# A change to a kernel

A Trainium2 kernel in Tile. Each change is traced through the code before it is run; then its result is given, and at the end why.

## The inputs

From the reference program:

~~~python
kernel_name = 'mk_hybrid_d1_jaxref_r4_ea9ce1'
~~~

The reference program's inputs, by name, type and shape:

~~~text
L0_attn_a_x: float32 [4, 1024, 512]
L0_attn_a_in_proj_w: float32 [2192, 512]
L0_attn_a_conv_w: float32 [1152, 4]
L0_attn_a_conv_b: float32 [1152]
L0_attn_a_dt_bias: float32 [16]
L0_attn_a_A_log: float32 [16]
L0_attn_a_D: float32 [16]
L0_attn_a_norm_w: float32 [1024]
L0_attn_a_out_proj_w: float32 [512, 1024]
L0_attn_b_in_proj_w: float32 [512, 2368]
L0_attn_b_conv_w: float32 [1280, 4]
L0_attn_b_conv_b: float32 [1280]
L0_attn_b_A_log: float32 [64]
L0_attn_b_D: float32 [64]
L0_attn_b_dt_bias: float32 [64]
L0_attn_b_norm_w: float32 [1024]
L0_attn_b_out_proj_w: float32 [1024, 512]
L0_ffn_in_gamma: float32 [512]
L0_ffn_in_beta: float32 [512]
L0_ffn_agg_w: float32 [512, 512]
L0_ffn_agg_b: float32 [512]
L0_ffn_pn_gamma: float32 [512]
L0_ffn_pn_beta: float32 [512]
L0_ffn_d1_w: float32 [512, 2048]
L0_ffn_d1_b: float32 [2048]
L0_ffn_d2_w: float32 [2048, 512]
L0_ffn_d2_b: float32 [512]
L0_ffn_bc_w: float32 [512, 512]
L0_ffn_bc_b: float32 [512]
L0_ffn_gate_w: float32 [512, 512]
L0_ffn_gate_b: float32 [512]
L0_ffn_out_gamma: float32 [512]
L0_ffn_out_beta: float32 [512]
~~~

## The kernel

This version passes the check below. Parts that the changes do not touch are left out, as marked.

~~~python
from contextlib import ExitStack
import concourse.bass as bass
import concourse.tile as tile
from concourse import mybir
from concourse.masks import make_identity
from concourse._compat import with_exitstack
F32 = mybir.dt.float32
BF16 = mybir.dt.bfloat16
F16 = mybir.dt.float16
AF = mybir.ActivationFunctionType
ALU = mybir.AluOpType
PSUM = bass.MemoryType.PSUM
P = 128
GC = 2
GT = GC * P
D = 512
KD = D // P
E = 1024
KE = E // P
FF = 2048
KF = FF // P
TAPS = 4
HIST = TAPS - 1
A_MIN = -200.0
A_SCALE = 2.0**-40
A_LOG_MAX = 88.0
A_ROUND = 1.5 * 2.0**15
LO_SCALE = 2.0**10
LOG_TERMS = [0.24393907, 0.21398561, 0.28620207, 0.3999871, 0.6666668, 2.0]
MASKED = -(2.0**15)
class Mixer:
    def __init__(self, name, heads, state, c_at, mup_z, mup_conv, eps, norm_after_gate):
        self.name = name
        self.heads = heads
        self.head = E // heads
        self.state = state
        self.mup_z = mup_z
        self.mup_conv = mup_conv
        self.eps = eps
        self.norm_after_gate = norm_after_gate
        self.conv = E + 2 * state
        self.tiles = self.conv // P
        self.z0 = 0
        self.h0 = E
        self.bc0 = 2 * E
        self.dt0 = E + self.conv
        self.cols = self.dt0 + heads
        self.c_tile, self.c_part = c_at
MIX_A = Mixer("a", 16, 64, (KE, 64), 1.0, 1.0, 1e-6, True)
MIX_B = Mixer("b", 64, 128, (KE + 1, 0), 0.25, 0.5, 1e-5, False)
# ... lines 51 to 88 left out
):
    nc = tc.nc
    NB, S, _ = x.shape
    NCH = S // P
    NT = NB * NCH
    const = ctx.enter_context(tc.tile_pool(name="const", bufs=1))
    xp = ctx.enter_context(tc.tile_pool(name="xp", bufs=6, reuse_waits="tile"))
    dr = ctx.enter_context(tc.tile_pool(name="dr", bufs=1, space=bass.MemoryType.DRAM))
    wts = ctx.enter_context(tc.tile_pool(name="wts", bufs=1))
    pp = ctx.enter_context(tc.tile_pool(name="pp", bufs=2, reuse_waits="tile"))
# ... lines 99 to 101 left out
    for part in ("a", "b"):
        streams.append([dr.tile([P, D], F32, tag=f"x{part}{i}", name=f"x{part}{i}") for i in range(NT)])
    streams.append([out_rows[i] for i in range(NT)])
    def load_x(src, i, name):
        t = xp.tile([P, D], F32, tag="x", name=name)
        nc.sync.dma_start(t, src[i])
        return t
    def load_big(tag, shape, src, name, parts):
        t = wts.tile(shape, F32, tag=tag, name=name)
        v = src.rearrange("(k p) n -> p k n", p=P)
        for i, (k0, k1, n0, n1) in enumerate(parts):
            eng = nc.sync if i % 2 == 0 else nc.gpsimd
            eng.dma_start(t[:, k0:k1, n0:n1], v[:, k0:k1, n0:n1])
        return t
    first_x = [load_x(x_rows, i, f"x_first{i}") for i in range(GC)]
    ident = const.tile([P, P], F32, tag="ident", name="ident")
    make_identity(nc, ident)
    ones = const.tile([P, P], F32, tag="ones", name="ones")
    nc.vector.memset(ones, 1.0)
    le = const.tile([P, P], F32, tag="le", name="le")
    nc.gpsimd.affine_select(
        out=le, in_=ones, compare_op=ALU.is_ge, fill=0.0, base=0, pattern=[[1, P]], channel_multiplier=-1
    )
    gt = const.tile([P, P], F32, tag="gt", name="gt")
    nc.gpsimd.affine_select(
        out=gt, in_=ones, compare_op=ALU.is_gt, fill=0.0, base=0, pattern=[[-1, P]], channel_multiplier=1
    )
    later = const.tile([P, P], BF16, tag="later", name="later")
    nc.vector.tensor_scalar(later, le, 1.0, -MASKED, ALU.subtract, ALU.mult)
    ident16 = const.tile([P, P], BF16, tag="ident16", name="ident16")
    nc.vector.tensor_copy(ident16, ident)
    neg_half = const.tile([P, 1], F32, tag="neg_half", name="neg_half")
    nc.vector.memset(neg_half, -0.5)
    def rsqrt(v):
        nc.gpsimd.tensor_tensor(v, v, neg_half[: v.shape[0]], ALU.pow)
    def layer_stats(pool, src, eps, tag, name, out=None):
        n = src.shape[0]
        st = pool.tile([P, 6], F32, tag=f"st_{tag}", name=f"st_{name}")
        nc.vector.bn_stats(st[:n], src)
        mv = pool.tile([P, 2], F32, tag=f"mv_{tag}", name=f"mv_{name}") if out is None else out
        nc.vector.bn_aggr(mv[:n], st[:n])
        nc.vector.tensor_scalar_add(mv[:n, 1:2], mv[:n, 1:2], eps)
        rsqrt(mv[:n, 1:2])
        return mv[:n]
    def normalize(dst, src, mv):
        nc.vector.tensor_scalar(dst, src, mv[:, 0:1], mv[:, 1:2], ALU.subtract, ALU.mult)
    def mixer(m, in_w, conv_w, conv_b, dt_bias, A_log, Dv, norm_w, out_w, src, dst, first, stats, last_step=None):
        NH, HD, N = m.heads, m.head, m.state
        HB = 4
        HT = P // HD
        HALF = NH // 2
        CT = max(HD, 32)
        CG = P // CT
        HC = CT // HD
        HW = 2 * HC - 1
        TS = NH // 16
        HP = max(NH, 32)
        LB = 4
        SH = P // N
        SW = E // SH
        NE = 2 * NH + NH // SH
        def state_at(half):
            return (slice(half * N, half * N + N), slice(0, 512)) if SH == 2 else (slice(0, N), slice(half * 512, half * 512 + 512))
        stack = ExitStack()
        with stack:
            wk = stack.enter_context(tc.tile_pool(name=f"wk_{m.name}", bufs=1, reuse_waits="tile"))
            sm = stack.enter_context(tc.tile_pool(name=f"sm_{m.name}", bufs=2, reuse_waits="tile"))
            p_mm = stack.enter_context(tc.tile_pool(name=f"mm_{m.name}", bufs=7, space=PSUM))
            p_y = stack.enter_context(tc.tile_pool(name=f"y_{m.name}", bufs=1, space=PSUM))
            dram = stack.enter_context(tc.tile_pool(name=f"cs_{m.name}", bufs=2, space=bass.MemoryType.DRAM))
            def mm(name):
                return p_mm.tile([P, 512], F32, tag="mm", name=name)
# ... lines 174 to 177 left out
            cw = wk.tile([P, m.tiles, TAPS], F32, tag="cw", name=f"cw_{m.name}")
            nc.sync.dma_start(cw, conv_w)
            cb = wk.tile([P, m.tiles], F32, tag="cb", name=f"cb_{m.name}")
            nc.sync.dma_start(cb, conv_b)
            nw = wk.tile([P, KE], F32, tag="nw", name=f"nw_{m.name}")
            nc.sync.dma_start(nw, norm_w)
            dtb = wk.tile([P, NH], F32, tag="dtb", name=f"dtb_{m.name}")
            nc.sync.dma_start(dtb, dt_bias.partition_broadcast(P))
            Ab = wk.tile([P, NH], F32, tag="Ab", name=f"Ab_{m.name}")
            nc.sync.dma_start(Ab, A_log.partition_broadcast(P))
            Dc = wk.tile([P, KE], F32, tag="Dc", name=f"Dc_{m.name}")
            d_heads = Dv.rearrange("(e h) -> h e", h=HT)
            for h in range(HT):
                nc.sync.dma_start(
                    Dc[h * HD : (h + 1) * HD, :], d_heads[h : h + 1, :].to_broadcast([HD, KE])
                )
            w_out = load_big("w2", [P, KE, D], out_w, f"w_out_{m.name}", [(0, KE, 0, D)])
            nc.vector.tensor_scalar_mul(cw, cw, 0.5 * m.mup_conv)
            nc.vector.tensor_scalar_mul(cb, cb, 0.5)
            nc.vector.tensor_scalar_min(Ab, Ab, A_LOG_MAX)
            nc.scalar.activation(Ab, Ab, AF.Exp)
            nc.vector.tensor_scalar_mul(Ab, Ab, -A_SCALE)
            for e in range(KE):
                nc.vector.tensor_scalar_mul(w_out[:, e, :], w_out[:, e, :], nw[:, e : e + 1])
            hdts = [
                wk.tile([P, NH // HC, HW, HD], F32, tag=f"hdt{i}", name=f"hdt_{m.name}_{i}") for i in range(2)
            ]
            if HC > 1:
                for t in hdts:
                    nc.gpsimd.memset(t, 0.0)
            eye = ident.rearrange("p (r w) -> p r w", w=32)
            flags = wk.tile([P, 2 * HB + 3], F32, tag="flags", name=f"flags_{m.name}")
            for i, at in enumerate(
                [slice(2 + h + 10 * lo, 7 + h + 10 * lo, 4) for lo in (0, 1) for h in range(HB)]
                + [slice(10 * lo, 10 * lo + 2) for lo in (0, 1)]
                + [slice(20, 21)]
            ):
                nc.vector.tensor_reduce(flags[:, i : i + 1], eye[:, :, at], mybir.AxisListType.XY, ALU.add)
            heads4, first2, row20 = flags[:, :HB], flags[:, 2 * HB : 2 * HB + 1], flags[:, 2 * HB + 2 :]
            nc.vector.scalar_tensor_tensor(
                heads4, flags[:, HB : 2 * HB], 1.0 / LO_SCALE, heads4, ALU.mult, ALU.add
            )
            nc.vector.scalar_tensor_tensor(
                first2, flags[:, 2 * HB + 1 : 2 * HB + 2], 1.0 / LO_SCALE, first2, ALU.mult, ALU.add
            )
            pasts, sums = [], []
            for i in range(2):
                past = wk.tile([P, TS, P], F16, tag=f"past{i}", name=f"past_{m.name}_{i}")
                nc.vector.tensor_scalar_mul(
                    past.rearrange("p t s -> p (t s)"), first2.to_broadcast([P, TS * P]), -1.0
                )
                nc.vector.tensor_scalar(past[:, :, 64:], past[:, :, 64:], row20, None, ALU.add)
                upto = wk.tile([P, TS, HB, P], F16, tag=f"upto{i}", name=f"upto_{m.name}_{i}")
                for t in range(TS):
                    nc.vector.tensor_copy(upto[:, t], heads4.unsqueeze(2).to_broadcast([P, HB, P]))
                    nc.vector.scalar_tensor_tensor(
                        upto[:, t, :, :64],
                        row20.unsqueeze(1).to_broadcast([P, HB, 64]),
                        MASKED,
                        upto[:, t, :, :64],
                        ALU.mult,
                        ALU.add,
                    )
                pasts.append(past)
                sums.append(upto)
            sign = wk.tile([P, 1], F32, tag="sign", name=f"sign_{m.name}")
            nc.vector.memset(sign, -1.0)
            nc.vector.memset(sign[HP : 2 * HP], -LO_SCALE)
            gc = 0.5 * m.mup_z
            later_on = []
            def catch_up():
                while later_on:
                    later_on.pop(0)()
            small = []
            def large(*args, **kw):
                nc.tensor.matmul(*args, **kw)
                if small:
                    small.pop(0)()
            def finish(part):
                while any(p is part for p, _ in pending):
                    small.pop(0)()
            pending = []
            def defer(part, steps, first=False):
                runs = []
                for n, step in enumerate(steps):
                    last = n == len(steps) - 1
                    if last:
                        pending.append((part, None))
                    def run(step=step, last=last):
                        step()
                        if last:
                            pending[:] = [p for p in pending if p[0] is not part]
                    runs.append(run)
                small[:] = runs + small if first else small + runs
            class Group:
                def __init__(self, b, g):
                    self.b, self.g = b, g
                    self.tag = f"{m.name}_{b}_{g}"
                    self.xs = []
                    self.early = {}
                    for c in range(GC):
                        i = b * NCH + g * GC + c
                        self.xs.append(first[i] if i < len(first) else load_x(src, i, f"x_{self.tag}_{c}"))
                    tiles = [b * NCH + g * GC + c for c in range(GC)]
                    self.steps = [] if last_step is None else [last_step(i, x) for i, x in zip(tiles, self.xs)]
            def norm(f, prev):
                tag = f.tag
                mv = sm.tile([P, GC, 3], F32, tag="mv_x", name=f"mv_{tag}")
                def measure(c):
                    st = sm.tile([P, 6], F32, tag="st_x", name=f"st_{tag}_{c}")
                    nc.vector.bn_stats(st, f.xs[c])
                    nc.vector.bn_aggr(mv[:, c, 0:2], st)
                    nc.vector.tensor_scalar_add(mv[:, c, 1:2], mv[:, c, 1:2], 1e-5)
                    rsqrt(mv[:, c, 1:2])
                if f.steps:
                    for n in range(6):
                        for c in reversed(range(GC)):
                            if 0 <= n - 2 * c < 4:
                                next(f.steps[c])
                            if n - 2 * c == 3:
                                measure(c)
# ... lines 299 to 305 left out
                for c in range(GC):
                    nc.vector.scalar_tensor_tensor(mv[:, c, 2:3], mv[:, c, 0:1], -1.0, mv[:, c, 1:2], ALU.mult, ALU.mult)
                    xn = wk.tile([P, D], F32, tag="xn", name=f"xn_{tag}_{c}", bufs=2)
                    nc.scalar.activation(xn, f.xs[c], AF.Identity, bias=mv[:, c, 2:3], scale=mv[:, c, 1:2])
                    xns.append(xn)
                yield
                yield
                if not f.steps:
                    yield
                xnT = f.xnT = wk.tile([P, KD, HIST + GT], F32, tag="xnT", name=f"xnT_{tag}", bufs=3)
# ... lines 316 to 319 left out
                def turn(c, k, tps={}):
                    if k == 0:
                        tps[c] = mm(f"tpx_{tag}_{c}")
                    nc.tensor.transpose(tps[c][:, k * P : (k + 1) * P], xns[c][:, k * P : (k + 1) * P], ident)
                    if k == KD - 1:
                        nc.scalar.copy(
                            xnT[:, :, HIST + c * P : HIST + (c + 1) * P], tps[c].rearrange("p (k t) -> p k t", k=KD)
                        )
                defer(xnT, [lambda c=c, k=k: turn(c, k) for c in range(GC) for k in range(KD)])
                yield
            def front(f, behind):
# ... lines 331 to 333 left out
                f.Bc = wk.tile([N, GT], F32, tag="Bc", name=f"Bc_{tag}", bufs=2)
                f.Cc = wk.tile([P, GT], F32, tag="Cc", name=f"Cc_{tag}", bufs=2)
                f.hs = []
                us = {}
                def convolve(j):
# ... lines 339 to 347 left out
                    u = us[j] = wk.tile([P, GT], F32, tag="u", name=f"u_{tag}_{j}", bufs=3)
# ... lines 349 to 351 left out
                    for k in range(1, TAPS):
                        nc.vector.scalar_tensor_tensor(
                            u, ps[:, k : k + GT], cw[:, j, k : k + 1], u, ALU.mult, ALU.add
                        )
                def silu(j):
                    u = us.pop(j)
                    th = wk.tile([P, GT], F32, tag="th", name=f"th_{tag}_{j}", bufs=2)
                    nc.scalar.activation(th, u, AF.Tanh)
                    if j >= KE:
                        if j == KE:
                            nc.vector.scalar_tensor_tensor(f.Bc, th[:N], 1.0, u[:N], ALU.add, ALU.mult)
                        if j == m.c_tile:
                            q = slice(m.c_part, m.c_part + N)
                            for i in range(SH):
                                nc.vector.scalar_tensor_tensor(
                                    f.Cc[i * N : i * N + N], th[q], 1.0, u[q], ALU.add, ALU.mult
                                )
                        return
                    if j % 2 == 0:
                        f.hs.append(wk.tile([P, 2, GT], F32, tag="h", name=f"h_{tag}_{j}", bufs=8))
                    nc.vector.scalar_tensor_tensor(f.hs[-1][:, j % 2, :], th, 1.0, u, ALU.add, ALU.mult)
                v = sm.tile([P, GC, NH], F32, tag="v", name=f"v_{tag}", bufs=1)
                pds = []
                def project_dt(c, k):
                    if k == 0:
                        pds.append(mm(f"pd_{tag}_{c}"))
                    nc.tensor.matmul(
                        pds[c][:, :NH],
                        xnT[:, k, HIST + c * P : HIST + (c + 1) * P],
                        w_in[:, k, m.dt0 : m.dt0 + NH],
                        start=(k == 0),
                        stop=(k == KD - 1),
                    )
                    if k == KD - 1:
                        nc.vector.tensor_add(v[:, c, :], pds[c][:, :NH], dtb)
                defer(v, [lambda c=c, k=k: project_dt(c, k) for c in range(GC) for k in range(KD)], True)
                f.zs = []
                held = []
                def gate(n):
# ... lines 391 to 403 left out
                    if q == 1:
                        tz = wk.tile([P, 512], F32, tag="t2k", name=f"tz_{tag}_{rr}", bufs=4)
                        nc.scalar.activation(tz, pz, AF.Tanh, scale=gc)
                        later_on.append(lambda: gated(pz, tz))
                def gated(pz, tz):
                    z = wk.tile([P, 2, GT], F32, tag="z", name=f"z_{tag}_{len(f.zs)}", bufs=7)
                    nc.vector.scalar_tensor_tensor(z.rearrange("p e t -> p (e t)"), tz, 1.0, pz, ALU.add, ALU.mult)
                    f.zs.append(z)
                def softplus():
                    finish(v)
                    dt = f.dt = sm.tile([P, GC, NH], F32, tag="dt", name=f"dt_{tag}")
                    nc.vector.tensor_scalar_max(dt, v, 0.0)
                    nc.vector.scalar_tensor_tensor(v, dt, -2.0, v, ALU.mult, ALU.add)
                    yield
                    exu = wk.tile([P, 512], F32, tag="t2k", name=f"exu_{tag}", bufs=4)
# ... lines 419 to 429 left out
                    for term in LOG_TERMS[1:-1]:
                        nc.vector.scalar_tensor_tensor(v, v, term, u1, ALU.add, ALU.mult)
                    nc.vector.scalar_tensor_tensor(v, v, LOG_TERMS[-1], ex, ALU.add, ALU.mult)
                    nc.vector.tensor_add(dt, dt, v)
                    yield
                    a = f.a = sm.tile([P, GC, NH], F32, tag="a", name=f"a_{tag}")
                    nc.vector.tensor_mul(a, dt, Ab.unsqueeze(1).to_broadcast([P, GC, NH]))
                    nc.vector.tensor_scalar(a, a, A_MIN * A_SCALE, 1.0 / A_SCALE, ALU.max, ALU.mult)
                    parts = wk.tile([P, 512], F32, tag="t2k", name=f"parts_{tag}", bufs=4)
                    parts = parts[:, : GC * 2 * HP].rearrange("p (c i h) -> p c i h", c=GC, i=2)
                    if HP > NH:
                        nc.gpsimd.memset(parts, 0.0)
                    hi, lo = parts[:, :, 0, :NH], parts[:, :, 1, :NH]
                    nc.vector.tensor_scalar(hi, a, A_ROUND, A_ROUND, ALU.add, ALU.subtract)
                    nc.vector.tensor_sub(lo, a, hi)
                    yield
                    yield
                    pcs = mm(f"pcs_{tag}")
                    for c in range(GC):
                        nc.tensor.matmul(
                            pcs[: 2 * HP, c * P : (c + 1) * P],
                            parts[:, c, :, :].rearrange("p i h -> p (i h)"),
                            le,
                            start=True,
                            stop=True,
                        )
                    rows = slice(0, 2 * HP)
                    ncs = wk.tile([P, 512], F32, tag="t2k", name=f"ncs_{tag}", bufs=4)
                    two = wk.tile([P, 2, GT], F16, tag="two", name=f"two_{tag}")
                    nc.scalar.activation(ncs[rows, :GT], pcs[rows, :GT], AF.Identity, scale=sign[rows])
                    nc.scalar.activation(two[rows, 0], pcs[rows, :GT], AF.Identity, scale=sign[rows])
                    nc.vector.tensor_sub(two[rows, 1], ncs[rows, :GT], two[rows, 0])
                    f.cs = dram.tile([GC, 2 * HP // 4, 2, 4, P], F16, tag="cs", name=f"csd_{tag}")
                    for c in range(GC):
                        for j in range(2):
                            nc.sync.dma_start(f.cs[c, :, j], two[rows, j, c * P : (c + 1) * P])
                    yield
                order = [*range(KE, m.tiles), *range(KE)]
                steps = [("gate", n) for n in range(2)] + [("conv", n) for n in range(3)]
                steps += [("gate", n) for n in (2, 3)] + [("conv", n) for n in range(3, len(order))]
                steps += [("gate", n) for n in range(4, 8)]
                more = norm(behind, f if behind.b == f.b else None) if behind is not None else iter(())
                soft = softplus()
                for at, (kind, n) in enumerate(steps):
                    if kind == "gate":
                        if n == 5:
# ... lines 476 to 479 left out
                    else:
                        convolve(order[n])
                        if n > 0:
                            silu(order[n - 1])
                    if at >= (4 if last_step is None else 2):
                        next(more, None)
                    if at >= 6:
                        next(soft, None)
                    yield 1.75 if kind == "gate" else 1.9
                yield 0.0
            def heads_of(ap):
                return ap.rearrange("p (h d) -> p h d", d=HD)
            def over_head(ap, parts, n):
                return ap.unsqueeze(2).to_broadcast([parts, n, HD])
            def packed(t, n):
                return t[:, n, 0::2, :]
            def lay_sums(f, c):
                k = f.b * NCH + f.g * GC + c
                past, upto = pasts[k % 2], sums[k % 2]
                upto = upto.rearrange("(r w) t h l -> r w t h l", w=32)
                for i in range(2):
                    rows = f.cs[c, i * HP // 4 : (i * HP + NH) // 4].rearrange("(t r) j h l -> t r j h l", r=4)
                    for j in range(2):
                        nc.sync.dma_start(upto[:, 10 * i + j], rows[:, :, j].rearrange("t r h l -> r t h l"))
                    for r in range(4):
                        p0 = 32 * r + 10 * i + 2
                        nc.sync.dma_start(past[p0 : p0 + 2 * HB], rows[:, r].rearrange("t j h l -> (j h) t l"))
            state = {"S": None, "tail": iter(())}
            def tail(f, c, sqs):
                i = f.b * NCH + f.g * GC + c
                tag = f"{m.name}_{i}"
                cols = slice(c * P, (c + 1) * P)
                pout = mm(f"pout_{tag}")
                ssq = mm(f"ssq_{tag}")
                for e in range(KE):
                    on = dict(start=(e == 0), stop=(e == KE - 1))
                    nc.tensor.matmul(pout, f.hs[e // 2][:, e % 2, cols], w_out[:, e, :], **on)
                    nc.tensor.matmul(ssq[:, 0:1], sqs[e // 4][:, e % 4, :], ones[:, 0:1], **on)
                po = wk.tile([P, D], F32, tag="t2k", name=f"out_{tag}", bufs=4)
                rs = sm.tile([P, 1], F32, tag="rs", name=f"rs_{tag}", bufs=1)
                def leave():
                    nc.scalar.copy(po, pout)
                    nc.vector.tensor_scalar(rs, ssq[:, 0:1], 1.0 / E, m.eps, ALU.mult, ALU.add)
                    rsqrt(rs)
                later_on.append(leave)
                yield
                nc.vector.tensor_scalar_mul(rs, rs, gc)
                nc.vector.scalar_tensor_tensor(f.xs[c], po, rs, f.xs[c], ALU.mult, ALU.add)
                later_on.append(lambda: nc.scalar.dma_start(dst[i], f.xs[c]))
                layer_stats(sm, f.xs[c], 1e-5, "g", f"g{tag}", out=stats[:, i, 0:2])
                later_on.append(
                    lambda: nc.vector.scalar_tensor_tensor(
                        stats[:, i, 2:3], stats[:, i, 0:1], -1.0, stats[:, i, 1:2], ALU.mult, ALU.mult
                    )
                )
                yield
            def prologue(f, c):
                i = f.b * NCH + f.g * GC + c
                tag = f"{m.name}_{i}"
                cols = slice(c * P, (c + 1) * P)
                hdt = hdts[i % 2]
                got = {}
                def turn(half, q):
                    if q == 0:
                        got["tp"] = mm(f"tph_{tag}_{half}")
                    tp = got["tp"]
                    nc.tensor.transpose(tp[:, q * P : (q + 1) * P], f.hs[half * 2 + q // 2][:, q % 2, cols], ident)
                    if q < 3:
                        return
                    n = slice(half * HALF // HC, (half + 1) * HALF // HC)
                    nc.vector.tensor_mul(
                        packed(hdt, n),
                        tp.rearrange("p (n u d) -> p n u d", u=HC, d=HD),
                        f.dt[:, c, half * HALF : (half + 1) * HALF]
                        .rearrange("p (n u) -> p n u", u=HC)
                        .unsqueeze(3)
                        .to_broadcast([P, HALF // HC, HC, HD]),
                    )
                    later_on.append(lambda: skip(half))
                def skip(half):
                    for e in range(4 * half, 4 * half + 4):
                        h = f.hs[e // 2][:, e % 2, cols]
                        nc.scalar.activation(h, h, AF.Identity, scale=Dc[:, e : e + 1])
                def sums_of(q):
# ... lines 564 to 566 left out
                    if q == 0:
                        nc.tensor.matmul(misc[:, :P], f.Bc[:, cols], f.Cc[:N, cols], start=True, stop=True)
                    elif q < 3:
                        nc.tensor.matmul(
                            misc[:, P + (q - 1) * NH : P + q * NH], (le, gt)[q - 1], f.a[:, c, :], start=True, stop=True
                        )
                    elif q == 3:
                        for i in range(SH):
                            nc.tensor.matmul(
                                misc[i * N : i * N + N, P + 2 * NH : P + NE],
                                ones[:, :N],
                                f.a[:, c, i * NH // SH : (i + 1) * NH // SH],
                                start=True,
                                stop=True,
                                skip_group_check=True,
                            )
                    else:
                        nc.tensor.transpose(misc[:, P + NE : P + NE + N], f.Bc[:, cols], ident[:N, :N])
                        Gm = wk.tile([P, P], F32, tag="Gm", name=f"Gm_{tag}", bufs=2)
                        nc.vector.tensor_mul(Gm, misc[:, :P], le)
                        ea = sm.tile([P, NE], F32, tag="ea", name=f"ea_{tag}", bufs=2)
                        nc.scalar.activation(ea, misc[:, P : P + NE], AF.Exp)
                        Bt = wk.tile([P, N], F32, tag="Bt", name=f"Bt_{tag}", bufs=2)
                        nc.scalar.copy(Bt, misc[:, P + NE : P + NE + N])
                        f.early[c] = Gm, ea, Bt
                return [lambda q=q: sums_of(q) for q in range(5)] + [
                    lambda half=half, q=q: turn(half, q) for half in range(2) for q in range(4)
                ]
            def chunk(f, c, following):
                ci = f.g * GC + c
                i = f.b * NCH + ci
                tag = f"{m.name}_{i}"
                cols = slice(c * P, (c + 1) * P)
                begin, end = ci == 0, ci == NCH - 1
                hs, zs, a, Bc, Cc = f.hs, f.zs, f.a, f.Bc, f.Cc
                past, upto = pasts[i % 2], sums[i % 2]
                last = state["tail"]
                hdt = hdts[i % 2]
                finish(f)
                Gm, ea, Bt = f.early[c]
                el, er, et = ea[:, :NH], ea[:, NH : 2 * NH], ea[:, 2 * NH :]
                if c + 1 < GC:
                    defer(f, prologue(f, c + 1))
                def decays(t):
                    sg = [mm(f"seg_{tag}_{t}_{r}").rearrange("p (h l) -> p h l", h=HB) for r in range(4)]
                    for r in range(4):
                        for q in range(2):
                            at = slice(64 * q, 64 * q + 64)
                            nc.tensor.matmul(
                                sg[r][at, :, at],
                                ident16[at, at],
                                later[at, at].unsqueeze(1).to_broadcast([64, HB, 64]),
                                start=True,
                                stop=False,
                                skip_group_check=True,
                            )
                    for r in range(4):
                        rows = slice(32 * r, 32 * r + 21)
                        nc.tensor.matmul(
                            sg[r], past[rows, t, :], upto[rows, t], start=False, stop=True, skip_group_check=True
                        )
                    Ls = []
                    for r0 in (0, 2):
                        L = wk.tile([P, 2, HB, P], F32, tag="L", name=f"L_{tag}_{t}_{r0}", bufs=LB)
                        for r in range(2):
                            nc.scalar.activation(L[:, r], sg[r0 + r], AF.Exp)
                        Ls.append(L)
                    return Ls
                def weigh(Ls):
                    for L in Ls:
                        Lr = L.rearrange("p r h l -> p (r h) l")
                        nc.vector.tensor_mul(Lr, Lr, Gm.unsqueeze(1).to_broadcast([P, 2 * HB, P]))
                def inner(t, Ls, half, py, started):
                    for n in range(2 * HB):
                        if CG == 4:
                            u, cg = divmod(n, CG)
                            e, r, hq = 2 * t + half, cg // 2, cg % 2 * 2 + u
                        else:
                            r, hq = divmod(n, HB)
                            e, cg, u = 4 * half + 2 * r + hq // 2, hq % 2, 0
                        h = e * HT + cg * HC + u
                        nc.tensor.matmul(
                            py[cg * CT : (cg + 1) * CT, e % 4, :],
                            hdt[:, h // HC, u : u + HC, :],
                            Ls[half][:, r, hq, :],
                            start=not started[cg],
                            stop=False,
                            skip_group_check=True,
                        )
                        started[cg] = True
                tmps = []
                def from_state():
                    pos = []
                    for half in range(2):
                        rows, hsl = state_at(half)
                        po = mm(f"po_{tag}_{half}")
                        nc.tensor.matmul(po, Cc[rows, cols], state["S"][rows, hsl], start=True, stop=True)
                        pos.append(po)
                    for half, po in enumerate(pos):
                        tmp = wk.tile([P, 512], F32, tag="yo", name=f"yo_{tag}_{half}", bufs=2)
# ... lines 667 to 670 left out
                def open_y(half):
                    py = p_y.tile([P, 4, P], F32, tag="y", name=f"py_{tag}_{half}")
                    if not begin:
                        for q in range(4):
                            nc.tensor.matmul(
                                py[:, q, :],
                                tmps[half][:, q * P : (q + 1) * P],
                                ident,
                                start=(q == 0),
                                stop=False,
                                skip_group_check=True,
                            )
                    return py, [not begin] * CG
                sqs = []
                def close_y(half, py):
                    sq = wk.tile([P, 4, P], F32, tag="sq", name=f"sq_{tag}_{half}", bufs=2)
# ... lines 687 to 698 left out
                def to_state():
# ... lines 700 to 702 left out
                    for q in range(2 // SH):
                        pst = mm(f"pst_{tag}_{q}")
                        for half in range(q, q + SH):
                            rows, hsl = state_at(half)
                            nc.tensor.matmul(
                                pst[rows],
                                Bt,
                                hdr[:, half * 512 : half * 512 + 512],
                                start=True,
                                stop=True,
                                skip_group_check=True,
                            )
                        if begin:
# ... lines 716 to 723 left out
                if not end:
                    hdr = wk.tile([P, E], F32, tag="hdr", name=f"hdr_{tag}")
                    nc.gpsimd.tensor_mul(
                        hdr.rearrange("p (n u d) -> p n u d", u=HC, d=HD),
                        packed(hdt, slice(0, NH // HC)),
                        er.rearrange("p (n u) -> p n u", u=HC).unsqueeze(3).to_broadcast([P, NH // HC, HC, HD]),
                    )
                    if begin:
                        Sp = wk.tile([P, SW], F32, tag="S", name=f"S_{tag}")
# ... lines 733 to 737 left out
                if CG == 4:
# ... lines 739 to 741 left out
                    weigh(L1)
                    py, on = open_y(0)
                    for half in range(2):
                        inner(0, L0, half, py, on)
                    L2 = decays(2)
                    yield 3.0
                    weigh(L2)
                    for half in range(2):
                        inner(1, L1, half, py, on)
                    close_y(0, py)
                    to_state()
# ... lines 753 to 755 left out
                    weigh(L3)
                    py, on = open_y(1)
                    for half in range(2):
                        inner(2, L2, half, py, on)
                    yield 2.2
                    for half in range(2):
                        inner(3, L3, half, py, on)
                    close_y(1, py)
                else:
# ... lines 765 to 768 left out
                    for half in range(2):
                        py, on = open_y(half)
                        inner(0, L0, half, py, on)
                        close_y(half, py)
                        yield 3.8
# ... lines 774 to 778 left out
            with tc.manual_schedule(
                engines={
                    mybir.EngineType.PE,
                    mybir.EngineType.DVE,
                    mybir.EngineType.Activation,
                    mybir.EngineType.Pool,
                }
            ):
# ... lines 787 to 815 left out
    def ffn(r, src, dst, stats):
        CG = P // 32
        KQ = KF // CG
        stack = ExitStack()
        with stack:
            wk = stack.enter_context(tc.tile_pool(name=f"wk_f{r}", bufs=1, reuse_waits="tile"))
            sm = stack.enter_context(tc.tile_pool(name=f"sm_f{r}", bufs=4, reuse_waits="tile"))
            sgs = [dr.tile([P, D], F32, tag=f"sg{i}", name=f"sgd_{r}_{i}") for i in range(NT)] if dst is None else None
            p_tp = stack.enter_context(tc.tile_pool(name=f"tp_f{r}", bufs=2, space=PSUM))
            p_g = stack.enter_context(tc.tile_pool(name=f"g_f{r}", bufs=2, space=PSUM))
            p_t = stack.enter_context(tc.tile_pool(name=f"t_f{r}", bufs=2, space=PSUM))
            p_c = stack.enter_context(tc.tile_pool(name=f"c_f{r}", bufs=2, space=PSUM))
            def row(src, tag, parts=P, pool=wk):
                t = pool.tile([parts, D], F32, tag=tag, name=f"{tag}_{r}", bufs=1)
                nc.gpsimd.dma_start(t, src.partition_broadcast(parts))
                return t
            def col(src, tag, n):
                t = wk.tile([P, n], F32, tag=tag, name=f"{tag}_{r}")
                nc.sync.dma_start(t, src)
                return t
            d2_rows = d2_w.rearrange("(s r) n -> s r n", s=2)
            w_d2b = wk.tile([P, KF // 2, D], F32, tag="d2b_w", name=f"d2b_w_{r}")
            w_agg = wk.tile([P, KD, D], F32, tag="aggbc", name=f"agg_{r}")
            gw = wk.tile([P, KD, D], F32, tag="gw", name=f"gw_{r}")
# ... lines 840 to 850 left out
            gam, bet, bcb = row(out_gamma, "gam", pool=pp), row(out_beta, "bet", pool=pp), row(bc_b, "bcb", NB)
            def spread(ap):
                return ap.unsqueeze(2).to_broadcast([P, ap.shape[1], NB])
            def zero_columns(tag, n):
                t = wk.tile([P, n, 32], F32, tag=tag, name=f"{tag}_{r}")
                nc.gpsimd.memset(t, 0.0)
                return t
            tnT = zero_columns("tnT", KD)
            hT = zero_columns("hT", KF)
            sums = wk.tile([P, NB], F32, tag="sums", name=f"sums_{r}")
            nc.vector.tensor_copy(sums, ident[:, 0:NB])
            for g in range(1, CG):
                nc.vector.tensor_add(sums, sums, ident[:, 32 * g : 32 * g + NB])
            def to_columns(src, n, name):
                tp = p_c.tile([P, 512], F32, tag="c", name=name)
                for k in range(n):
                    nc.tensor.transpose(
                        tp[:, k * NB : (k + 1) * NB], src[:, k * P : (k + 1) * P], ident[:NB, :NB]
                    )
                return tp[:, : n * NB].rearrange("p (k b) -> p k b", k=n)
            def bank(name):
                return p_t.tile([P, D], F32, tag="t", name=name)
            def split_project(src, weight, name):
                ps = bank(name)
                n = len(weight)
                for k in range(n // CG):
                    for g in range(CG):
                        kk = g * (n // CG) + k
                        nc.tensor.matmul(
                            ps[32 * g : 32 * (g + 1), :],
                            src[:, kk, :],
# ... lines 882 to 885 left out
                rows = wk.tile([P, D], F32, tag="rows", name=f"rows_{name}", bufs=2)
# ... lines 887 to 890 left out
            xl = wk.tile([NB, D], F32, tag="row", name=f"xl_{r}")
# ... lines 892 to 898 left out
            th = wk.tile([NB, D], F32, tag="thought", name=f"thought_{r}")
# ... lines 900 to 902 left out
            for s in range(4):
                tag = f"{r}_{s}"
                tn = wk.tile([NB, D], F32, tag="row", name=f"tn_{tag}")
# ... lines 906 to 918 left out
                hr = wk.tile([P, D], F32, tag="rows", name=f"hr_{tag}", bufs=2)
                nc.scalar.copy(hr, ps)
                tp = p_c.tile([P, 512], F32, tag="c", name=f"tph_{tag}")
# ... lines 922 to 933 left out
            def gate(i):
                tag = f"{r}_{i}"
                xi = load_x(src, i, f"x_f{tag}")
                xn = wk.tile([P, D], F32, tag="xn", name=f"xn_f{tag}", bufs=3)
                nc.scalar.activation(xn, xi, AF.Identity, bias=stats[:, i, 2:3], scale=stats[:, i, 1:2])
                tp = p_tp.tile([P, 512], F32, tag="tp", name=f"tpg_{tag}")
                for k in range(KD):
                    nc.tensor.transpose(tp[:, k * P : (k + 1) * P], xn[:, k * P : (k + 1) * P], ident)
                xnT = wk.tile([P, KD, P], F32, tag="xnT", name=f"xnT_f{tag}", bufs=2)
                nc.scalar.copy(xnT.rearrange("p k t -> p (k t)"), tp)
                ps = p_g.tile([P, 512], F32, tag="g", name=f"g_ps_{tag}")
                for k in range(KD):
                    nc.tensor.matmul(ps, xnT[:, k, :], gw[:, k, :], start=(k == 0), stop=(k == KD - 1))
                sg = wk.tile([P, D], F32, tag="sg", name=f"sg_{tag}", bufs=NT if sgs is None else 3)
# ... lines 948 to 955 left out
            w_bc = wk.tile([P, KD, D], F32, tag="aggbc", name=f"bc_{r}")
            nc.sync.dma_start(w_bc, bc_w.rearrange("(k p) n -> p k n", p=P))
            nc.vector.tensor_scalar_mul(bcb, bcb, 0.5)
            thT = wk.tile([P, KD, NB], F32, tag="thT", name=f"thT_{r}")
# ... lines 960 to 963 left out
            hb = wk.tile([NB, D], F32, tag="row", name=f"hb_{r}")
            nc.vector.scalar_tensor_tensor(hb, ps[:NB], 0.5, bcb, ALU.mult, ALU.add)
            hbd = dr.tile([NB, D], F32, tag="hb", name=f"hbd_{r}")
            nc.sync.dma_start(hbd, hb)
            hbc = {}
            def last_step(i, xi):
# ... lines 970 to 972 left out
                if b not in hbc:
                    hbc[b] = pp.tile([P, D], F32, tag="hbc", name=f"hbc_{r}_{b}")
                    nc.sync.dma_start(hbc[b], hbd[b].partition_broadcast(P))
                if sgs is not None:
                    sg = pp.tile([P, D], F32, tag="sgl", name=f"sgl_{tag}")
                    nc.sync.dma_start(sg, sgs[i])
                def steps():
                    nc.vector.scalar_tensor_tensor(sg, sg, 1.0, hbc[b], ALU.add, ALU.mult)
                    if dst is None:
                        o = pp.tile([P, D], F32, tag="o", name=f"o_{tag}", bufs=1)
                    else:
                        o = wk.tile([P, D], F32, tag="xn", name=f"o_{tag}", bufs=3)
# ... lines 985 to 1004 left out
    stats = [pp.tile([P, NT, 3], F32, tag="stats", name=f"stats_{r}") for r in range(2)]
# ... lines 1006 to 1009 left out
def _columns(v):
    return v.reshape(-1, P).T
def _taps(w):
    return w.reshape(-1, P, TAPS).transpose(1, 0, 2)
_A, _B, _F = "L0_attn_a_", "L0_attn_b_", "L0_ffn_"
_INS = [
# ... lines 1016 to 1049 left out
def kernel(**inputs):
# ... lines 1051 to 1055 left out
    for name, lay in _INS:
# ... lines 1057 to 1059 left out
        args.append(nc.dram_tensor(f"in_{name}", a.shape, mybir.dt.from_np(a.dtype), kind="ExternalInput").ap())
    shape = inputs[_A + "x"].shape
    args.append(nc.dram_tensor("out_0", shape, F32, kind="ExternalOutput").ap())
# ... lines 1063 to 1067 left out
~~~

## The check

Each version is built for the chip and then run in the instruction-level simulator with its race detector on. The run must end, and the outputs must be finite and agree with the reference within bounds. A version can fail by a data race, a semaphore race, a deadlock, NaN or inf, wrong values, a read of memory that it has not written, or a refusal by the build. The simulator fills memory that was never written with NaN and refuses most reads of bytes that still belong to an earlier tile. Tile gives a tile its slot at its first write; tiles of one tag take their slots in the order in which the code first writes them, while other ready work may be reordered; a deadlock over slots is found when the kernel is built. The race detector takes semaphore waits and drains, with what follows from them, as order. Queue order serves between TensorE's matmuls and transposes, except in the row-tile case below; on another engine it does not order a compute instruction's write after an earlier compute instruction's read, whatever the distance. It also counts as data races, when nothing orders them, two engines on one PSUM bank and 32-partition quadrant, reads included; two matmuls from different row tiles of one tiling mode into one bank and quadrant; and two Pool instructions in which different Q7 cores both read or both write the same 16 partitions, the cores being counted from each operand's start partition. A wait on an engine's compute instruction covers its earlier compute instructions. Most reads of SBUF or PSUM bytes last written under another tensor's name are refused, padding included.

## Change 1, to the kernel above

~~~diff
--- before.py
+++ after.py
@@ -206,38 +206,37 @@
                 for t in hdts:
                     nc.gpsimd.memset(t, 0.0)
             eye = ident.rearrange("p (r w) -> p r w", w=32)
-            flags = wk.tile([P, 2 * HB + 3], F32, tag="flags", name=f"flags_{m.name}")
+            flags = wk.tile([P, 2 * HB + 5], F32, tag="flags", name=f"flags_{m.name}")
             for i, at in enumerate(
                 [slice(2 + h + 10 * lo, 7 + h + 10 * lo, 4) for lo in (0, 1) for h in range(HB)]
                 + [slice(10 * lo, 10 * lo + 2) for lo in (0, 1)]
-                + [slice(20, 21)]
+                + [slice(20 + n, 21 + n) for n in range(3)]
             ):
                 nc.vector.tensor_reduce(flags[:, i : i + 1], eye[:, :, at], mybir.AxisListType.XY, ALU.add)
-            heads4, first2, row20 = flags[:, :HB], flags[:, 2 * HB : 2 * HB + 1], flags[:, 2 * HB + 2 :]
+            heads4, first2 = flags[:, :HB], flags[:, 2 * HB : 2 * HB + 1]
             nc.vector.scalar_tensor_tensor(
                 heads4, flags[:, HB : 2 * HB], 1.0 / LO_SCALE, heads4, ALU.mult, ALU.add
             )
             nc.vector.scalar_tensor_tensor(
                 first2, flags[:, 2 * HB + 1 : 2 * HB + 2], 1.0 / LO_SCALE, first2, ALU.mult, ALU.add
             )
+            steps = [(slice(0, 64), slice(64, P)), (slice(0, 32), slice(32, 64)), (slice(64, 96), slice(96, P))]
+            steps = [(flags[:, 2 * HB + 2 + n : 2 * HB + 3 + n], *at) for n, at in enumerate(steps)]
             pasts, sums = [], []
             for i in range(2):
                 past = wk.tile([P, TS, P], F16, tag=f"past{i}", name=f"past_{m.name}_{i}")
                 nc.vector.tensor_scalar_mul(
                     past.rearrange("p t s -> p (t s)"), first2.to_broadcast([P, TS * P]), -1.0
                 )
-                nc.vector.tensor_scalar(past[:, :, 64:], past[:, :, 64:], row20, None, ALU.add)
+                for on, _, s in steps:
+                    nc.vector.tensor_scalar(past[:, :, s], past[:, :, s], on, None, ALU.add)
                 upto = wk.tile([P, TS, HB, P], F16, tag=f"upto{i}", name=f"upto_{m.name}_{i}")
                 for t in range(TS):
                     nc.vector.tensor_copy(upto[:, t], heads4.unsqueeze(2).to_broadcast([P, HB, P]))
-                    nc.vector.scalar_tensor_tensor(
-                        upto[:, t, :, :64],
-                        row20.unsqueeze(1).to_broadcast([P, HB, 64]),
-                        MASKED,
-                        upto[:, t, :, :64],
-                        ALU.mult,
-                        ALU.add,
-                    )
+                    for on, l, _ in steps:
+                        to = upto[:, t, :, l]
+                        spread = on.unsqueeze(1).to_broadcast([P, HB, l.stop - l.start])
+                        nc.vector.scalar_tensor_tensor(to, spread, MASKED, to, ALU.mult, ALU.add)
                 pasts.append(past)
                 sums.append(upto)
             sign = wk.tile([P, 1], F32, tag="sign", name=f"sign_{m.name}")
@@ -610,18 +609,18 @@
                 def decays(t):
                     sg = [mm(f"seg_{tag}_{t}_{r}").rearrange("p (h l) -> p h l", h=HB) for r in range(4)]
                     for r in range(4):
-                        for q in range(2):
-                            at = slice(64 * q, 64 * q + 64)
+                        for q in range(4):
+                            at = slice(32 * q, 32 * q + 32)
                             nc.tensor.matmul(
                                 sg[r][at, :, at],
                                 ident16[at, at],
-                                later[at, at].unsqueeze(1).to_broadcast([64, HB, 64]),
+                                later[at, at].unsqueeze(1).to_broadcast([32, HB, 32]),
                                 start=True,
                                 stop=False,
                                 skip_group_check=True,
                             )
                     for r in range(4):
-                        rows = slice(32 * r, 32 * r + 21)
+                        rows = slice(32 * r, 32 * r + 23)
                         nc.tensor.matmul(
                             sg[r], past[rows, t, :], upto[rows, t], start=False, stop=True, skip_group_check=True
                         )
~~~

### Trace

1. The hunks in order.
 - `flags` grows from 11 to 13 fp32 columns (tag "flags", 8 bytes more per partition).
 - The last selector becomes three slices, 20:21, 21:22 and 22:23. `row20` goes.
 - New list `steps` holds a flag column with an `l` slice and an `s` slice.
 - `past` gets three adds in place of one; `upto` gets three masked adds per `t` in place of one.
 - In `decays` the mask matmuls go from two 64x64 blocks per bank to four 32x32 blocks, and the contraction rows of the `past` matmul go from 21 to 23.
 - No pool, tag, semaphore or DMA is added.

2. Do the flag columns line up? `enumerate` counts 8 head slices (i = 0..7), 2 for `first2` (8, 9), then 10, 11 and 12. The width `2 * HB + 5` is 13. `flags[:, 2 * HB + 2 + n : 2 * HB + 3 + n]` gives 10:11, 11:12 and 12:13. Each is written by `tensor_reduce` before use. `eye` views the identity as (r w) with w = 32, so column 10+n is 1 where p mod 32 = 20+n and 0 elsewhere. The operand stays a `[P, 1]` fp32 scalar, as VectorE takes.

3. Do the Python names hold? In `steps = [(flags[...], *at) for n, at in enumerate(steps)]` the old list is evaluated first. `front` assigns its own `steps`, `defer` takes `steps` as a parameter, and the others are `f.steps` attributes or sit in `ffn`. `spread` in `mixer` is a tensor view, while the function `spread` is local to `ffn`. `on`, `s`, `l` and `to` are loop locals; `tail` and `chunk` assign their own `on`. In `for on, _, s in steps` the tuple is (flag, l, s), so `past` takes the third member and `upto` the second. `l.stop - l.start` is 64, 32, 32. Nothing collides in the printed lines.

4. Do rows 21 and 22 collide with anything written each chunk? `lay_sums` writes `upto[:, 10 * i + j]`, which are rows 0, 1, 10 and 11 of each 32. It writes `past[p0 : p0 + 2 * HB]` with p0 = 32r + 10i + 2, which are rows 2..9 and 12..19. The head slices reach at most 12 + 3 + 4 = 19. Rows 20..22 are untouched after setup and persist, because each `past` and `upto` tag has one slot and is allocated once. All 128 partitions of `past` come from `tensor_scalar_mul` and all of `upto` from `tensor_copy`, so the two additional contraction rows hold written data. The setup adds run outside `manual_schedule`, and Tile tracks their read-modify-write dependences.

5. Does the mask still cover every s > l? Output is [s, h, l]. With blocks of 32, the pairs below the diagonal are (1,0), (2,0), (2,1), (3,0), (3,1) and (3,2).
 - Row 20 has `past` = 1 for s in 64..127 and `upto` = -32768 for l in 0..63: the four pairs (2,0), (2,1), (3,0), (3,1).
 - Row 21 has s in 32..63 and l in 0..31: (1,0).
 - Row 22 has s in 96..127 and l in 64..95: (3,2).
 - The diagonal blocks come from `later[at, at]`, which is (le - 1) * 32768, so -32768 where l < s and 0 elsewhere.
 Each pair is masked exactly once, and no pair with s <= l is hit. -32768 is exact in fp16. A positive decay difference is bounded by 127 * 200 = 25400, so the masked exponent stays below -7000 and `Exp` gives 0.

6. Do the accumulate bits give the right result? The Trainium skill's PSUM page says that a `first_mm` matmul clears the bits of the bank over the quadrants it writes and sets the bits of its columns. For r = 0: q = 0 writes partitions 0..31, columns 0..31 of each h; q = 1 clears only quadrant 1 and writes columns 32..63; q = 3 likewise for quadrant 3 with columns 96..127. No start=True lands in a quadrant already masked. The `past` matmul with `start=False` then adds on the diagonal blocks and overwrites elsewhere. In an off-diagonal block such as (0,1), the bits are clear and the overwrite gives the plain sum. Every column of the bank is written by N = HB * 128 = 512. The values agree with the old scheme.

7. Are the small operands legal? `ident16[at, at]` and `later[at, at]` start at partitions 0, 32, 64 and 96, and the output starts at the same partition, so the tile position is (32q, 32q). The skill's TensorE page allows both coordinates at 0/32/64/96. The moving view is `[32, HB, 32]` against the output `[32, HB, 32]`, 128 columns. Both inputs are bf16. The `past` slice 32r : 32r+23 stays in one row group, ending at 118 for r = 3.

8. Can mask matmuls of different row tiles collide with each other? For one bank, q = 0 and q = 1 use row tiles 0 and 32 but write quadrants 0 and 1. The check's rule names one bank and one quadrant, and the four masks of a bank write different quadrants. Masks for different r go to different banks.

9. Can a mask collide with the `past` matmul of its bank? For r = 0 the `past` matmul uses row tile 0 and writes all four quadrants; the mask q = 1 used row tile 32 and wrote quadrant 1. These are different row tiles in one bank and quadrant, with no wait between them but queue order. The race rule names row tiles of one tiling mode. The mask is K = 32, M = 32, a 32x32 tile. The `past` matmul is K = 23, M = 128, a 32x128 tile. Those are two tile shapes, hence two modes.

10. How does that compare with the old pairing? Before, 64x64 against 32x128 also crossed row tiles (mask rows 64..127, `past` r = 0 rows 0..31), so mode difference was what separated them. Now the row size is the same 32 on both sides and only the column size differs. If a mode were named by row size alone, q = 1 against r = 0 would count as a race. The Trainium skill does not define a mode beyond the tile addressed by row and column masks; with row and column both counted, the pair stays in different modes. The `past` matmuls among themselves are one mode with four row tiles, but go to four banks.

11. Does anything else depend on the matmul count? `decays` calls `nc.tensor.matmul` directly, not `large`, so the popping of `small` is unchanged. The ScalarE `Exp` of `sg[r]` still follows the `past` matmul that writes the whole bank. The mm pool of 7 banks is used as before. Lines left out in `close_y`, `to_state` and `front` do not decide any of this.

12. Weighing: values, bits, indices, names and initialisation all hold. The riskiest new access is the 32x32 mask q = 1, 2 or 3 in the same bank and quadrant as the 32x128 `past` matmul of another row group. The line that closes it is `sg[r], past[rows, t, :], upto[rows, t]`, whose M = 128 gives another tile shape. A data race there is the leading alternative. The forecast is a pass.

Verdict before the run: it passes the check (chance of passing: 69 in 100).

### Result

The version passed the check. It also gave the right result on a Trainium2 chip.

## Why change 1 passed

A near version produced NaN or inf:

~~~text
NonfiniteError: dt.float32@seg_a_0_0_0_565_set:[[512, 128], [1, 512]]_acted has 32512 nonfinite elements, 49.609375%
~~~

From that version to this one (the hunks that bear on the fault; one other is left out):

~~~diff
--- before.py
+++ after.py
@@ -27,4 +28,5 @@
 LO_SCALE = 2.0**10
 LOG_TERMS = [0.24393907, 0.21398561, 0.28620207, 0.3999871, 0.6666668, 2.0]
+MASKED = -(2.0**15)
 class Mixer:
     def __init__(self, name, heads, state, c_at, mup_z, mup_conv, eps, norm_after_gate):
@@ -125,4 +127,8 @@
         out=gt, in_=ones, compare_op=ALU.is_gt, fill=0.0, base=0, pattern=[[-1, P]], channel_multiplier=1
     )
+    later = const.tile([P, P], BF16, tag="later", name="later")
+    nc.vector.tensor_scalar(later, le, 1.0, -MASKED, ALU.subtract, ALU.mult)
+    ident16 = const.tile([P, P], BF16, tag="ident16", name="ident16")
+    nc.vector.tensor_copy(ident16, ident)
     neg_half = const.tile([P, 1], F32, tag="neg_half", name="neg_half")
     nc.vector.memset(neg_half, -0.5)
@@ -201,8 +207,9 @@
                     nc.gpsimd.memset(t, 0.0)
             eye = ident.rearrange("p (r w) -> p r w", w=32)
-            flags = wk.tile([P, 2 * HB + 2], F32, tag="flags", name=f"flags_{m.name}")
+            flags = wk.tile([P, 2 * HB + 5], F32, tag="flags", name=f"flags_{m.name}")
             for i, at in enumerate(
                 [slice(2 + h + 10 * lo, 7 + h + 10 * lo, 4) for lo in (0, 1) for h in range(HB)]
                 + [slice(10 * lo, 10 * lo + 2) for lo in (0, 1)]
+                + [slice(20 + n, 21 + n) for n in range(3)]
             ):
                 nc.vector.tensor_reduce(flags[:, i : i + 1], eye[:, :, at], mybir.AxisListType.XY, ALU.add)
@@ -212,6 +219,8 @@
             )
             nc.vector.scalar_tensor_tensor(
-                first2, flags[:, 2 * HB + 1 :], 1.0 / LO_SCALE, first2, ALU.mult, ALU.add
+                first2, flags[:, 2 * HB + 1 : 2 * HB + 2], 1.0 / LO_SCALE, first2, ALU.mult, ALU.add
             )
+            steps = [(slice(0, 64), slice(64, P)), (slice(0, 32), slice(32, 64)), (slice(64, 96), slice(96, P))]
+            steps = [(flags[:, 2 * HB + 2 + n : 2 * HB + 3 + n], *at) for n, at in enumerate(steps)]
             pasts, sums = [], []
             for i in range(2):
@@ -220,7 +229,13 @@
                     past.rearrange("p t s -> p (t s)"), first2.to_broadcast([P, TS * P]), -1.0
                 )
+                for on, _, s in steps:
+                    nc.vector.tensor_scalar(past[:, :, s], past[:, :, s], on, None, ALU.add)
                 upto = wk.tile([P, TS, HB, P], F16, tag=f"upto{i}", name=f"upto_{m.name}_{i}")
                 for t in range(TS):
                     nc.vector.tensor_copy(upto[:, t], heads4.unsqueeze(2).to_broadcast([P, HB, P]))
+                    for on, l, _ in steps:
+                        to = upto[:, t, :, l]
+                        spread = on.unsqueeze(1).to_broadcast([P, HB, l.stop - l.start])
+                        nc.vector.scalar_tensor_tensor(to, spread, MASKED, to, ALU.mult, ALU.add)
                 pasts.append(past)
                 sums.append(upto)
@@ -595,6 +610,19 @@
                     sg = [mm(f"seg_{tag}_{t}_{r}").rearrange("p (h l) -> p h l", h=HB) for r in range(4)]
                     for r in range(4):
-                        rows = slice(32 * r, 32 * r + 20)
-                        nc.tensor.matmul(sg[r], past[rows, t, :], upto[rows, t], start=True, stop=True)
+                        for q in range(4):
+                            at = slice(32 * q, 32 * q + 32)
+                            nc.tensor.matmul(
+                                sg[r][at, :, at],
+                                ident16[at, at],
+                                later[at, at].unsqueeze(1).to_broadcast([32, HB, 32]),
+                                start=True,
+                                stop=False,
+                                skip_group_check=True,
+                            )
+                    for r in range(4):
+                        rows = slice(32 * r, 32 * r + 23)
+                        nc.tensor.matmul(
+                            sg[r], past[rows, t, :], upto[rows, t], start=False, stop=True, skip_group_check=True
+                        )
                     Ls = []
                     for r0 in (0, 2):
@@ -607,7 +635,5 @@
                     for L in Ls:
                         Lr = L.rearrange("p r h l -> p (r h) l")
-                        nc.vector.scalar_tensor_tensor(
-                            Lr, Lr, 1.0, Gm.unsqueeze(1).to_broadcast([P, 2 * HB, P]), ALU.min, ALU.mult
-                        )
+                        nc.vector.tensor_mul(Lr, Lr, Gm.unsqueeze(1).to_broadcast([P, 2 * HB, P]))
                 def inner(t, Ls, half, py, started):
                     for n in range(2 * HB):
~~~

`Exp` stays finite only if no entry with s > l reaches it large and positive; the mask pushes them all far below zero first. That mask comes in two parts, as it did before the change with blocks of 64, so a missed or doubly cleared block is the easiest way to break it. Diagonal blocks of 32 come from `later[at, at].unsqueeze(1).to_broadcast([32, HB, 32])`. The six blocks below them come from rows 20, 21 and 22 through `steps = [(slice(0, 64), slice(64, P)), (slice(0, 32), slice(32, 64)), (slice(64, 96), slice(96, P))]`, and only `rows = slice(32 * r, 32 * r + 23)` brings all three into the contraction. The `past` matmul with `start=False` adds on the diagonal blocks and overwrites elsewhere, as the skill's PSUM page states for `has_written`.

The near version has none of this: one matmul over 20 rows with `start=True`, and `ALU.min` in `weigh` clamping only after `Exp`. Its message counts 32512 nonfinite elements in a `seg` result after activation. 128 * 127 / 2 = 8128 pairs with s > l, times HB = 4, is 32512 of 65536: exactly the whole later triangle. The rule that fails it is the check's own: no NaN or inf on the way.

The trace in hindsight. The forecast was right. Steps 5 and 6 decided it: the six blocks are each masked once, and the bits give add on the diagonal, overwrite elsewhere. The near version's 32512 matches the triangle that step 5 covers. Step 9 ("two tile shapes, hence two modes") and step 12's closing of that risk rested on a guess about what a tiling mode is; the skill does not define it. The pass settles that the checker raises no race for the 32-row masks against the `past` matmul. The chip run gave the right result, but does not prove the mode reading. Step 11 set aside left-out lines without using them.

To carry over. When a causal mask is split into smaller diagonal blocks plus flag rows, check that every block below the diagonal is covered once before `Exp`, that the contraction slice includes each new row, and that no `start=True` clears a quadrant already masked.
